# A change to a kernel

A Trainium2 kernel in raw Bass. Each change is traced through the code before it is run; then its result is given, and at the end why.

## The inputs

From the reference program:

~~~python
kernel_name = 'mk_recurrent_d2_jaxref_r4_1934f0'
~~~

The reference program's inputs, by name, type and shape:

~~~text
L0_attn_x: float32 [8, 512, 256]
L0_attn_w_qkv: float32 [768, 256]
L0_attn_w_out: float32 [256, 256]
L0_ffn_w_gate: int32 [768, 256]
L0_ffn_w_up: int32 [768, 256]
L0_ffn_w_down: int32 [256, 768]
L1_attn_in_proj_w: float32 [256, 768]
L1_attn_in_proj_b: float32 [768]
L1_attn_short_w: float32 [256, 1, 3]
L1_attn_short_b: float32 [256]
L1_attn_fw1: float32 [1, 64]
L1_attn_fb1: float32 [64]
L1_attn_fw2: float32 [64, 128]
L1_attn_fb2: float32 [128]
L1_attn_fw3: float32 [128, 512]
L1_attn_fb3: float32 [512]
L1_attn_out_w: float32 [256, 256]
L1_attn_out_b: float32 [256]
L1_ffn_wg1: float32 [256, 64]
L1_ffn_bg1: float32 [64]
L1_ffn_wg2: float32 [64, 40]
L1_ffn_bg2: float32 [40]
L1_ffn_We: float32 [20, 256, 256]
L1_ffn_be: float32 [20, 256]
~~~

## The kernel

This version passes the check below. Parts that the changes do not touch are left out, as marked.

~~~python
import math
import numpy as np
import concourse.bass as bass
from concourse import mybir
from contextlib import ExitStack
F32 = mybir.dt.float32
F32R = mybir.dt.float32r
F16 = mybir.dt.float16
I32 = mybir.dt.int32
U32 = mybir.dt.uint32
ALU = mybir.AluOpType
ACT = mybir.ActivationFunctionType
AX = mybir.AxisListType
P = 128
B, T, C = 8, 512, 256
# ... lines 16 to 27 left out
NE, TOPK = 20, 2
NBLK = B * T * TOPK // P + NE
CAP = B * T
NROWS = NE * CAP
FQ = 512
NQ = FQ // P
HI, LO = 0, 1
# ... lines 35 to 38 left out
PAIRS = ((HI, HI), (HI, LO), (LO, HI))
Q_PARTS, K_PARTS = zip(*PAIRS)
def at_least(eng, sem, value):
    if isinstance(value, int) and value <= 0:
        return
    eng.wait_ge(sem, value)
def program(nc, x, wqkvT, woutT, wguT, wdT, wg1, bg1, wg2, bg2, winT, bin_, short, wo2, bo2, fw1, fb1, fw2, fb2,
# ... lines 46 to 49 left out
    slots_in = nc.dram_tensor("slots_in", (NROWS, C), F32, kind="Internal").ap()
    slots_out = nc.dram_tensor("slots_out", (NBLK * P, C), F32, kind="Internal").ap()
    ctx = ExitStack()
    with ctx:
        sem = lambda name: ctx.enter_context(nc.semaphore(name))
# ... lines 55 to 60 left out
        def keep(name, shape, dt=F32):
            off = cursor[0]
            cursor[0] += size(shape, dt)
            return nc.alloc_sbuf_tensor_at(name, shape, dt, offset=off)
# ... lines 65 to 91 left out
        before = keep("before", [P, P], F16)
        ones16 = keep("ones16", [P, P], F16)
        ident16 = keep("ident16", [P, P], F16)
        mask16 = keep("mask16", [P, P], F16)
        Wqkv_at = cursor[0]
        Wqkv = keep("Wqkv", [P, 2, CC, 3 * C], F32R)
        xin_at = cursor[0]
        xin = keep("xin", [P, NT, C])
        xn_at = cursor[0]
        xn = keep("xn", [P, NT, C])
        Wgu_at = cursor[0]
        Wgu = keep("Wgu", [P, CC, 2 * FF], F32R)
        Wd_at = cursor[0]
        Wd = keep("Wd", [P, NF, C], F32R)
        xnT_at = cursor[0]
        xnT = keep("xnT", [P, 2, CC, T], F32R)
        qs_at = cursor[0]
        qs = keep("qs", [KS, NH, T], F32R)
        ks = keep("ks", [KS, NH, T], F32R)
        V_at = cursor[0]
        V = keep("V", [P, NT, NH, 2 * HD])
        G = keep("G", [P, NT, C])
        xres = keep("xres", [P, NT, C])
        (qhl, khl), e1 = share(("qhl", [P, 2, 2, T], F32R), ("khl", [P, 2, 2, T], F32R))
        (OT, On), e2 = share(("OT", [P, NG, T], F32), ("On", [P, NT, C], F32))
        cursor[0] = max(e1, e2)
        xn2T_at = cursor[0]
        (xn2T,), _ = share(("xn2T", [P, 2, CC, T], F32R))
        (OnT,), _ = share(("OnT", [P, CC, T], F32))
        cursor[0] += size([P, 2, CC, T], F32R)
        hgT = keep("hgT", [P, T])
        Wout = keep("Wout", [P, CC, C])
        Wg1 = keep("Wg1", [P, 2, CC, P], F32R)
        Wg2 = keep("Wg2", [HG, NE])
        bg1c = keep("bg1c", [P, 1])
        bg2b = keep("bg2b", [P, NE])
        neghalf = keep("neghalf", [P, NT])
        lg = keep("lg", [P, NT, NE])
        lge = keep("lge", [P, NT, NE])
        small = keep("small", [P, 4, NT])
        top8 = keep("top8", [P, NT, 8])
        idx8 = keep("idx8", [P, NT, 8], U32)
        stats2 = keep("stats2", [P, NT, 6])
        mv2 = keep("mv2", [P, NT, 2])
        veps2 = keep("veps2", [P, NT])
        rstd2 = keep("rstd2", [P, NT])
# ... lines 138 to 143 stand in the diff
        mv = keep("mv", [P, NT, 2])
        veps = keep("veps", [P, NT])
        rstd = keep("rstd", [P, NT])
        early_at = cursor[0]
        mrow = keep("mrow", [2 * GH * NT, P])
        stats = keep("stats", [P, NT, 6])
        wes_at = cursor[0]
        (PT,), e1 = share(("PT", [P, 2, GH, 1280], F32))
        (sil, h32, h), e2 = share(("sil", [P, 2, T], F32), ("h32", [P, 2, T], F32), ("h", [P, NF, 2, T], F32R))
        assert 4 * T * (4 + 2 * FIRST_HALF) <= 4 * GH * 1280
        (st_qkv, st_gu, st_d, st_g1), e3 = share(
            ("st_qkv", [P, CC, 3 * C], F32), ("st_gu", [P, CC, 2 * FF], I32),
            ("st_d", [P, NF, C], I32), ("st_g1", [P, CC, P], F32))
        cursor[0] = max(e1, e2, e3)
        assert cursor[0] <= nc.sbuf_usable_end
        cursor[0] = Wqkv_at
        fw1s = keep("fw1s", [1, 64]); posr = keep("posr", [1, T]); fb1c = keep("fb1c", [64, 1])
        fw2s = keep("fw2s", [64, P]); fb2c = keep("fb2c", [P, 1]); fw3s = keep("fw3s", [P, C])
        fb3b = keep("fb3b", [P, C]); st_f = keep("st_f", [P, 2, FQ]); h1s = keep("h1s", [64, T])
        assert cursor[0] <= xin_at
        HN = at("HN", [P, 2, 2, C], Wqkv_at)
        tmp = at("tmp", [P, 4, 2 * C], Wqkv_at + size([P, 2, 2, C], F32))
        h2s = at("h2s", [P, T], xin_at)
        cursor[0] = xin_at + size([P, T], F32)
        ones = keep("ones", [P, P])
        per = keep("per", [P, 12, NE])
        peri = keep("peri", [P, 2, NE], I32)
        assert cursor[0] <= xn_at
        Zf = at("Zf", [P, NT, C], xn_at)
        cursor[0] = xn_at
        spread = keep("spread", [P, 2, NBLK])
        col = keep("col", [P, 4])
        tmq = at("tmq", [P, 4, 2 * C], xin_at)
        Fwd = at("Fwd", [P, 2, 2, FQ], Wgu_at, F32R)
        HA = at("HA", [P, 2, 2, C], Wgu_at + size(Fwd.shape, F32))
        HB = at("HB", [P, 2, 2, C], Wd_at)
        Wo2 = at("Wo2", [P, CC, C], Wd_at + size(HB.shape, F32))
        v2 = at("v2", [P, 2, NT, C], xnT_at, F32R)
        cursor[0] = xnT_at
        look = keep("look", [P, B * NT * TOPK, NE])
        row_last = keep("row_last", [P, B, NT, TOPK])
        row_more = keep("row_more", [P, B, NT, TOPK])
        assert cursor[0] <= qs_at
# ... lines 187 to 192 left out
        st_i = keep("st_i", [P, NQ, FQ])
# ... lines 194 to 196 left out
        Inv = keep("Inv", [P, 2, NQ, FQ], F32R)
# ... lines 198 to 206 left out
        AHEAD, RING, HALF = 12, 6, 3
        xb = at("xb", [P, AHEAD, C], blocks_at)
# ... lines 209 to 224 left out
        block_row = keep("block_row", [P, NBLK], I32)
# ... lines 226 to 232 left out
        def f(ap):
            return ap.bitcast(F32)
# ... lines 235 to 241 left out
        t_hi = sem("t_hi"); t_lo = sem("t_lo"); f_ps = sem("f_ps"); f_sb = sem("f_sb")
# ... lines 243 to 289 left out
        def back_whole(pe, b):
            pe.wait_ge(U["z_lo"], 2 * b + 1)
            at_least(pe, U["o_sb"], 2 * b)
            for m in range(CC):
                products(pe, PS[:, 6 + m, :], lambda i, c: Zs[:, i, 0, c, P * m:P * m + P],
                         lambda j, c: Inv[:, j, c, :], NQ, stop=False)
        def back_mixed(pe, b):
            pe.wait_ge(U["z_lo"], 2 * (b + 1))
            for m in range(CC):
                n = 0
                for c in range(NQ):
                    for i, j in PAIRS:
                        n += 1
                        last = pe.matmul(PS[:, 6 + m, T // 2:T], Zs[:, i, 1, c, P * m:P * m + P],
                                         Inv[:, j, c, 0:T // 2], start=False, stop=n == 3 * NQ,
# ... lines 305 to 332 left out
        def split_v_high(act, b):
            act.wait_ge(U["tr"], b + 1)
            at_least(act, U["vf_ps"], 4 * b)
            act.activation(v2[:, HI, :, :].rearrange("p (a t) c -> p a (t c)", a=2), PS[:, 4:6, :], ACT.Copy
# ... lines 337 to 343 left out
                               PS[:, n, :], ACT.Copy).then_inc(U["vf_sb"], 1)
        def split_z_high(act, b, z):
            if z == 0:
                act.wait_ge(U["dstep"], ND * b + 6)
                at_least(act, U["y_ps"], 2 * b)
            else:
                act.wait_ge(U["dstep"], ND * (b + 1))
            act.activation(Zs[:, HI, z, :, :], Z[:, z, :, :], ACT.Copy).then_inc(U["z_hi"], 1)
        def short_filter(dve, b):
            for k in (1, 2):
                for m in range(CC):
                    if k == 1:
                        dve.wait_ge(U["conv0"], 2 * b + m + 1)
                        at_least(dve, U["tr"], b)
                    else:
                        dve.wait_ge(U["conv"], 4 * b + m + 1)
                    if k == 2:
                        dve.wait_ge(U["vx_sb"], 4 * b + 2)
                        dve.wait_ge(U["edges"], 2 if b > 0 else 1)
                    dve.scalar_tensor_tensor(out=cv[:, 2 - k, m, :], in0=vt[:, m, k:k + T],
                                             scalar=shortc[:, m, k:k + 1],
                                             in1=cv[:, k - 1, m, :], op0=ALU.mult, op1=ALU.add
                                             ).then_inc(U["conv"], 1)
        def split_v_low(dve, b):
            dve.wait_ge(U["v2_hi"], b + 1)
            dve.tensor_tensor(v2[:, LO, :, :].rearrange("p (a t) c -> p a (t c)", a=2), PS[:, 4:6, :],
                              f(v2[:, HI, :, :]).rearrange("p (a t) c -> p a (t c)", a=2), ALU.subtract
                              ).then_inc(U["v2_lo"], 1)
        def split_z_low(dve, b, z):
            dve.wait_ge(U["z_hi"], 2 * b + z + 1)
            dve.tensor_tensor(Zs[:, LO, z, :, :], Z[:, z, :, :], f(Zs[:, HI, z, :, :]), ALU.subtract
                              ).then_inc(U["z_lo"], 1)
        def with_filter(dve, b, part):
            def step(ins):
                ins.then_inc(U["dstep"], 1)
            def done(n):
                dve.wait_ge(U["dstep"], ND * b + n)
            flat = lambda ap: ap.rearrange("p q c -> p (q c)")
            re = lambda h_: flat(Vf[:, h_, 0:2, :])
            im = lambda h_: flat(Vf[:, h_, 2:4, :])
            tb = lambda t_, h_: flat(t_[:, h_, :, :])
            def mul(at, a_, b_):
                step(dve.tensor_tensor(at, a_, b_, ALU.mult))
# ... lines 387 to 392 stand in the diff
                mul(t[1], im(0), tb(HB, 0))
                mul(t[2], re(0), tb(HB, 0))
            if part == 1:
                mul(t[3], im(0), tb(HN, 0))
                done(2)
                step(dve.tensor_tensor(flat(Z[:, 0, 0:2, :]), t[0], t[1], ALU.subtract))
                done(4)
                step(dve.tensor_tensor(flat(Z[:, 0, 2:4, :]), t[2], t[3], ALU.add))
            if part == 2:
                mul(q[0], re(0), tb(HA, 1))
                mul(q[1], im(0), tb(HB, 1))
                mul(q[2], re(0), tb(HB, 1))
            if part == 3:
                mul(q[3], im(0), tb(HN, 1))
                dve.wait_ge(U["vf_sb"], 4 * b + 4)
                done(6)
                mul(t[0], re(1), tb(HA, 0))
                mul(t[1], im(1), tb(HB, 0))
            if part == 4:
                mul(t[2], re(1), tb(HB, 0))
                mul(t[3], im(1), tb(HN, 0))
                done(10)
                step(dve.tensor_tensor(q[0], q[0], q[1], ALU.subtract))
            if part == 5:
                step(dve.tensor_tensor(q[2], q[2], q[3], ALU.add))
                done(14)
                step(dve.tensor_tensor(t[0], t[0], t[1], ALU.subtract))
                step(dve.tensor_tensor(t[2], t[2], t[3], ALU.add))
            if part == 6:
                done(17)
                at_least(dve, U["s_ps"], 2 * b)
                step(dve.tensor_tensor(flat(Z[:, 1, 0:2, :]), q[0], t[0], ALU.add))
                done(18)
                step(dve.tensor_tensor(flat(Z[:, 1, 2:4, :]), q[2], t[2], ALU.add))
        FILTER_PARTS = 7
        def filtered(dve, b):
            for part in range(FILTER_PARTS):
                with_filter(dve, b, part)
                if part == 2:
                    split_z_low(dve, b, 0)
        def gated(dve, b):
            for m in range(CC):
                dve.wait_ge(U["y_ps"], 2 * b + m + 1)
# ... lines 436 to 465 left out
        names = """x_in ln_var ln_std ln_done tx xnT_hi xnT_lo qk_ps qk_hi qk_lo v_ps v_sb
            gu_ps silu_sb h32_sb h_hi h_lo h_lo_last down_ps g_sb ln2_var ln2_std ln2_done cnt counted counts_in ranked sent t2 xn2T_hi xn2T_lo hg_ps hg_sb
            lg_ps lg_in lge_sb x1_out xn2T_out xres_in unit maxed m_parts mt mrow_sb m_in st_ps
            exped masked pv ot_sb otr rinv_sb on_sb ont ont_0 ont_1 op y_sb x1_sb step spare_clear"""
        S = {n: sem("s_" + n) for n in names.split()}
# ... lines 471 to 497 left out
        def route_step(dve, b, n, ins, wait=True):
# ... lines 499 to 522 left out
        def send(pool, t, k):
            pool.indirect_dma_start(slots_in, bass.IndirectOffsetOnAxis(
                rows_now[:, t, k:k + 1], axis=0), xn2[:, t, :], None
                ).then_inc(S["sent"], 16)
        with nc.Block() as block:
            @block.sync
            def _(sp):
# ... lines 530 to 576 left out
                def load_convolution():
# ... lines 578 to 582 left out
                    sp.dma_start(st_i[:, :, :], idft_c.rearrange("(c p) n -> p c n", p=P)).then_inc(U["inv_in"], 16)
# ... lines 584 to 643 left out
            @block.tensor
            def _(pe):
# ... lines 646 to 683 left out
                def gate_up(b, tiles, halves=range(2)):
                    for i in tiles:
# ... lines 686 to 703 left out
                        for half in halves:
                            o = FF * half + P * i
                            last = split_products(PS[:, bank + half, :],
                                                  lambda i_, c: Wgu[:, c, o:o + P],
                                                  lambda j, c: xnT[:, j, c, :], pairs=((HI, HI), (HI, LO)))
                            last.then_inc(S["gu_ps"], 1)
                def down(b, first):
                    for t in range(NT):
# ... lines 712 to 718 left out
                        for i in range(NF):
# ... lines 720 to 725 left out
                            for part in (HI, LO):
                                ins = pe.matmul(PS[:, t // 2, C * (t % 2):C * (t % 2) + C],
                                                 h[:, i, part, P * t:P * t + P], Wd[:, i, :],
                                                 start=(i == 0 and part == HI), stop=(i == NF - 1 and part == LO))
# ... lines 730 to 750 left out
                def counts(b, bank):
                    pe.wait_ge(S["cnt"], b + 1)
                    of = lambda t, n: cnt[:, t:t + n, :].rearrange("p t e -> p (t e)")
                    pe.matmul(PS[:, bank, 0:NE * NT], before[:, :], of(0, NT), start=True, stop=False, skip_group_check=True)
# ... lines 755 to 772 left out
                def filter_spectrum(half, part):
                    if half == 0 and part == 0:
                        pe.wait_ge(S["mrow_sb"], NG * B)
                        pe.wait_ge(f_lo, 1)
                        pe.wait_ge(t_lo, 1)
                    transform_part(pe, v2, 0, half, part, f_ps)
                def unit(b, g, u):
# ... lines 780 to 799 left out
                    places, _ = scores_of_unit(slot, u)
# ... lines 801 to 816 left out
                def transposed_scores(b, g, j):
# ... lines 818 to 823 left out
                    for n, piece in enumerate(PIECES):
                        if hd > 0:
                            pe.wait_ge(S["exped"], 48 * b + 3 * (hd - 1) + n + 1)
                        for kt, col, _ in piece:
# ... lines 828 to 947 left out
                pe.wait_ge(t_lo, 2)
# ... lines 949 to 963 left out
            @block.scalar
            def _(act):
                def split_x(b):
                    act.wait_ge(S["tx"], b + 1)
                    at_least(act, S["gu_ps"], 2 * NF * b)
                    act.activation(xnT[:, HI, :, :], PS[:, 4:6, :], ACT.Copy).then_inc(S["xnT_hi"], 1)
                def split_qk(b):
                    for m in range(4):
# ... lines 972 to 976 left out
                        act.activation(dst[:, m // 2, HI, :], PS[:, m % 2, :], ACT.Copy).then_inc(S["qk_hi"], 1)
# ... lines 978 to 995 left out
                def hidden(b, i):
# ... lines 997 to 999 left out
                    act.activation(h[:, i, HI, :], h32[:, i % 2, :], ACT.Copy).then_inc(S["h_hi"], 1)
# ... lines 1001 to 1011 left out
                def split_x1(b):
                    act.wait_ge(S["t2"], b + 1)
                    act.wait_ge(S["op"], 2 * (b + 1))
                    act.activation(xn2T[:, HI, :, :], PS[:, 2:4, :], ACT.Copy).then_inc(S["xn2T_hi"], 1)
                def route_hidden(b):
                    act.wait_ge(S["hg_ps"], b + 1)
                    act.activation(hgT[:, :], PS[:, 7, :], ACT.Gelu, bias=bg1c[:, 0:1]).then_inc(S["hg_sb"], 1)
# ... lines 1019 to 1052 left out
                def filter_hidden():
                    act.wait_ge(f_ps, 1)
                    act.activation(h1s[:, :], PS[0:64, 0, :], ACT.Gelu, bias=fb1c[:, 0:1]).then_inc(f_sb, 1)
                    act.wait_ge(f_ps, 2)
                    act.activation(h2s[:, :], PS[:, 1, :], ACT.Gelu, bias=fb2c[:, 0:1]).then_inc(f_sb, 1)
                def filter_high():
                    act.wait_ge(f_cf, 1)
                    act.activation(v2[:, HI, :, :], Zf[:, :, :], ACT.Copy).then_inc(f_hi, 1)
# ... lines 1061 to 1075 left out
                def sequence(b, first=False, last=False):
# ... lines 1077 to 1080 left out
                    if last:
                        act.wait_ge(m_in, 16 * 8)
                        act.activation(Fwd[:, HI, :, :], st_f[:, :, :], ACT.Copy).then_inc(t_hi, 1)
                    if last:
                        filter_hidden()
                    if not last:
                        split_qk(b + 1)
                    if not first:
                        route_hidden(b - 1)
                    if last:
                        filter_high()
                    attention(b, first, last)
                    if not last:
                        hidden(b + 1, 0)
                        hidden(b + 1, 1)
                        keep_v(b + 1)
                    if last:
                        act.wait_ge(U["win_in"], 16 * 3)
                        act.activation(Win[:, HI, :, :], st_win[:, :, :], ACT.Copy).then_inc(t_hi, 1)
                    split_output(b)
                    if not last:
                        silu_of_gate(b + 1, 2)
                        hidden(b + 1, 2)
                act.wait_ge(qkv_in, 16)
                act.activation(Wqkv[:, HI, :, :], st_qkv[:, :, :], ACT.Copy).then_inc(qkv_hi, 1)
                split_x(0)
                act.wait_ge(d_in, 16)
                act.activation(Wd[:, :, :], st_d[:, :, :], ACT.Copy).then_inc(d_sb, 1)
                split_qk(0)
                act.wait_ge(g1_in, 16)
                act.activation(Wg1[:, HI, :, :], st_g1[:, :, :], ACT.Copy).then_inc(g1_hi, 1)
                act.wait_ge(ident_in, 16)
                act.activation(ident16[:, :], ident[:, :], ACT.Copy).then_inc(id16, 1)
                for i in range(EARLY):
                    if i == 0:
                        act.wait_ge(gu_sb, 1)
                        act.wait_ge(qkv_lo, 1)
                        act.wait_ge(g1_lo, 1)
                    silu_of_gate(0, i)
                    hidden(0, i)
                act.wait_ge(v_ones, 1)
                act.wait_ge(rest_in, REST)
                keep_v(0)
                sequence(0, first=True)
                with act.Fori(1, B - 1) as b:
                    sequence(b)
                sequence(B - 1, last=True)
                act.wait_ge(U["inv_in"], 16)
# ... lines 1129 to 1134 stand in the diff
                route_exps(B - 1)
                projected(act, 0, (3,))
                next_rows_T(act, 1)
                split_v_high(act, 0)
                transformed(act, 0)
            @block.vector
            def _(dve):
                NORM_X = (xin, stats, mv, veps, rstd, xn, "ln_var", "ln_std", "ln_done")
                NORM_X1 = (xres, stats2, mv2, veps2, rstd2, xn2, "ln2_var", "ln2_std", "ln2_done")
                def norm_stats(b, norm):
                    src, st, _, _, _, _, var_sem, _, _ = norm
                    if norm is NORM_X:
                        dve.wait_ge(S["x_in"], 16 * (b + 1))
                    else:
                        dve.wait_ge(S["x1_sb"], b + 1)
                    for t in range(NT):
                        last = dve.bn_stats(st[:, t, :], src[:, t, :])
                    last.then_inc(S[var_sem], 1)
                def norm_variance(b, norm):
                    _, st, m_, ve, _, _, var_sem, _, _ = norm
                    dve.wait_ge(S[var_sem], 3 * b + 1)
                    dve.memset(idle_v[:, 0:1], 0.0)
                    for t in range(NT):
                        last = dve.bn_aggr(m_[:, t, :], st[:, t, :])
                    last.then_inc(S[var_sem], 1)
                    dve.wait_ge(S[var_sem], 3 * b + 2)
                    dve.tensor_scalar(ve[:, :], m_[:, :, 1], EPS, None, ALU.add).then_inc(S[var_sem], 1)
                def norm_rows(b, norm):
                    src, _, m_, _, rs, dst, _, std_sem, done_sem = norm
                    if norm is NORM_X:
                        at_least(dve, S["tx"], b)
                    dve.wait_ge(S[std_sem], b + 1)
                    for t in range(NT):
                        dve.tensor_scalar(dst[:, t, :], src[:, t, :], m_[:, t, 0:1], rs[:, t:t + 1],
                                          ALU.subtract, ALU.mult).then_inc(S[done_sem], 1)
                def norm(b, which):
                    norm_stats(b, which)
                    norm_variance(b, which)
                    norm_rows(b, which)
                def split_x(b):
                    dve.wait_ge(S["xnT_hi"], b + 1)
                    dve.tensor_tensor(xnT[:, LO, :, :], PS[:, 4:6, :], f(xnT[:, HI, :, :]), ALU.subtract
                                      ).then_inc(S["xnT_lo"], 1)
                def split_qk(b, tiles):
                    for m in tiles:
                        dve.wait_ge(S["qk_hi"], 4 * b + m + 1)
                        dst = khl if m % 2 else qhl
                        dve.tensor_tensor(dst[:, m // 2, LO, :], PS[:, m % 2, :], f(dst[:, m // 2, HI, :]),
                                          ALU.subtract).then_inc(S["qk_lo"], 1)
# ... lines 1184 to 1192 left out
                def last_hidden_low(b):
                    dve.wait_ge(S["h_hi"], NF * (b + 1))
                    dve.tensor_tensor(h[:, NF - 1, LO, :], h32[:, (NF - 1) % 2, :], f(h[:, NF - 1, HI, :]), ALU.subtract
                                      ).then_inc(S["h_lo_last"], 1)
                def route_logits(b):
# ... lines 1198 to 1202 left out
                    dve.tensor_tensor(lg[:, :, :], lg[:, :, :],
                                      small[:, 0, :].unsqueeze(2).to_broadcast([P, NT, NE]),
                                      ALU.subtract).then_inc(S["lg_in"], 1)
# ... lines 1206 to 1232 left out
                def maxima(b, g, u):
# ... lines 1234 to 1238 left out
                    _, all_of = scores_of_unit(slot, u)
                    dve.tensor_reduce(out=Mneg[:, 0, qt, heads[0]:heads[-1] + 1], in_=all_of, op=ALU.max, axis=AX.X,
                                      negate=True).then_inc(S["maxed"], 1)
                def parts_of_maxima(b, g):
# ... lines 1243 to 1247 left out
                    dve.tensor_copy(by_tile(HI), f(Mhi[:, :, :]))
                    dve.tensor_tensor(by_tile(LO), Mneg[:, 0, :, :], f(Mhi[:, :, :]), ALU.subtract
# ... lines 1250 to 1262 left out
                def filter_low():
                    dve.wait_ge(f_hi, 1)
                    dve.tensor_tensor(v2[:, LO, :, :], Zf[:, :, :], f(v2[:, HI, :, :]), ALU.subtract
# ... lines 1266 to 1321 left out
                def sequence(b, first=False, last=False, ahead=True):
# ... lines 1323 to 1351 left out
                    if not first:
                        dve.wait_ge(S["sent"], 128 * b)
                def split_x1(b):
                    dve.wait_ge(S["xn2T_hi"], b + 1)
                    dve.tensor_tensor(xn2T[:, LO, :, :], PS[:, 2:4, :], f(xn2T[:, HI, :, :]), ALU.subtract
                                      ).then_inc(S["xn2T_lo"], 1)
                def block_tables():
# ... lines 1359 to 1363 left out
                    step(dve.tensor_tensor(per[:, 3, :], next_row[:, :], first_row[:, :], ALU.subtract))
# ... lines 1365 to 1377 left out
                    step(dve.tensor_tensor(col[:, 1:2], tile_col[:, 0:1], col[:, 1:2], ALU.subtract))
# ... lines 1379 to 1384 left out
                    step(dve.tensor_tensor(per[:, 8, 0:NE - 1], last_start[:, 1:NE], last_start[:, 0:NE - 1],
                                           ALU.subtract))
# ... lines 1387 to 1393 left out
                    step(dve.tensor_tensor(per[:, 6, :], per[:, a, :], per[:, 0, :], ALU.subtract))
# ... lines 1395 to 1397 left out
                    dve.scalar_tensor_tensor(out=more[:, :], in0=per[:, 0, :], scalar=float(P), in1=per[:, 7, :],
                                             op0=ALU.mult, op1=ALU.subtract)
# ... lines 1400 to 1403 left out
                    dve.tensor_copy(block_row[:, :], PS[:, 4, 128:128 + NBLK])
# ... lines 1405 to 1411 left out
                dve.tensor_tensor(Wqkv[:, LO, :, :], st_qkv[:, :, :], f(Wqkv[:, HI, :, :]), ALU.subtract
# ... lines 1413 to 1422 left out
                dve.tensor_tensor(Wg1[:, LO, :, :], st_g1[:, :, :], f(Wg1[:, HI, :, :]), ALU.subtract
# ... lines 1424 to 1445 left out
            @block.gpsimd
            def _(pool):
                def power(b, ve, rs, var_sem, std_sem):
                    pool.wait_ge(S[var_sem], 3 * b + 3)
                    pool.tensor_tensor(rs[:, :], ve[:, :], neghalf[:, :], ALU.pow).then_inc(S[std_sem], 1)
                def hidden_low(b, i):
                    pool.wait_ge(S["h_hi"], NF * b + i + 1)
                    pool.tensor_tensor(h[:, i, LO, :], h32[:, i % 2, :], f(h[:, i, HI, :]), ALU.subtract
                                       ).then_inc(S["h_lo"], 1)
                def masks(b, ahead):
                    for g in range(NG):
                        if g == NG - 1 and ahead:
                            power(b + 2, veps, rstd, "ln_var", "ln_std")
                        for j in range(GH):
                            pool.wait_ge(S["exped"], 48 * b + 3 * (GH * g + j + 1))
                            pool.tensor_tensor(idle_p[:, GH * g + j:GH * g + j + 1], neghalf[:, 0:1],
                                               neghalf[:, 0:1], ALU.mult)
# ... lines 1463 to 1469 left out
                def sequence(b, first=False, last=False, ahead=True):
# ... lines 1471 to 1474 left out
                    if last:
                        pool.wait_ge(t_hi, 1)
                        pool.tensor_tensor(Fwd[:, LO, :, :], st_f[:, :, :], f(Fwd[:, HI, :, :]), ALU.subtract
                                           ).then_inc(t_lo, 1)
# ... lines 1479 to 1484 left out
                    if not first:
                        pool.wait_ge(S["spare_clear"], 16)
                        pool.wait_ge(S["ranked"], b)
                        pool.wait_ge(S["ln2_done"], NT * b)
                        pool.tensor_tensor(idle_v[:, 1:2], neghalf[:, 0:1], neghalf[:, 0:1], ALU.mult)
                        for k in range(2):
                            send(pool, 0, k)
                    if not last:
                        hidden_low(b + 1, 0)
                        hidden_low(b + 1, 1)
                    if not first:
                        for t in range(1, NT):
                            for k in range(2):
                                send(pool, t, k)
                    if not last:
                        hidden_low(b + 1, 2)
                pool.memset(neghalf[:, :], -0.5)
                pool.memset(mask16[:, :], 0.0).then_inc(w_ms, 1)
                pool.memset(ones16[:, :], 1.0).then_inc(w_ms, 1)
                pool.wait_ge(w_ms, 2)
                pool.affine_select(out=before[:, :], in_=ones16[:, :], compare_op=ALU.is_gt, fill=0.0, base=0,
                                   pattern=[[1, P]], channel_multiplier=-1)
                pool.affine_select(out=mask16[:, :], in_=mask16[:, :], compare_op=ALU.is_ge, fill=MASK, base=0,
                                   pattern=[[-1, P]], channel_multiplier=1).then_inc(w_ms, 1)
                for g in range(NG):
                    if g == 2:
                        power(0, veps, rstd, "ln_var", "ln_std")
                    pool.memset(f(ks[:, GH * g:GH * g + GH, :]), 0.0).then_inc(k_zero, 1)
                pool.memset(V[:, :, :, :], 1.0).then_inc(v_ones, 1)
                pool.wait_ge(k_zero, NG)
                pool.wait_ge(v_ones, 1)
                for g in range(NG):
                    pool.memset(f(ks[M0:M0 + 2, GH * g:GH * g + GH, :]), 1.0).then_inc(k_set, 1)
                pool.wait_ge(k_set, NG)
                for i in range(EARLY):
                    hidden_low(0, i)
                power(1, veps, rstd, "ln_var", "ln_std")
                sequence(0, first=True)
                with pool.Fori(1, B - 2) as b:
                    sequence(b)
                sequence(B - 2, ahead=False)
                sequence(B - 1, last=True, ahead=False)
                pool.wait_ge(t_hi, 2)
# ... lines 1528 to 1535 stand in the diff
                for t in range(NT):
                    for k in range(TOPK):
                        send(pool, t, k)
        xb_in = [sem(f"xb_in{h_}") for h_ in range(AHEAD // HALF)]
        yb_out = [sem(f"yb_out{h_}") for h_ in range(2)]
        transposed = sem("e_tr_of")
        NI = NBLK // RING
        POS_PARTS = 8
        def pos_in_blocks(dve, part):
            def step(n, ins):
                ins.then_inc(U["look"], 1)
                dve.wait_ge(U["look"], n)
            flat = lambda ap: ap.rearrange("p b t k -> p (b t k)")
            by_expert = lambda ap: ap.unsqueeze(2).to_broadcast([P, B * NT * TOPK, NE])
            of_expert = lambda ap: ap.unsqueeze(1).to_broadcast([P, B * NT * TOPK, NE])
            tables = ((shift, chosen), (last_start, row_last), (more, row_more))
            if part == 0:
                step(1, dve.tensor_tensor(look[:, :, :], of_expert(ramp[:, 0:NE]), by_expert(flat(chosen[:, :, :, :])),
                                          ALU.is_equal))
            elif part < 7:
                n = (part - 1) // 2
                table, of_row = tables[n]
                if part % 2:
                    step(part + 1, dve.tensor_tensor(look2[:, :, :], look[:, :, :], of_expert(table[:, :]), ALU.mult))
                else:
                    step(part + 1, dve.tensor_reduce(out=flat(of_row[:, :, :, :]), in_=look2[:, :, :], op=ALU.add,
                                                     axis=AX.X))
            else:
                rows = flat(row_in[:, :, :, :])
                step(8, dve.tensor_tensor(flat(row_last[:, :, :, :]), rows, flat(row_last[:, :, :, :]), ALU.is_ge))
                step(9, dve.tensor_tensor(flat(row_more[:, :, :, :]), flat(row_more[:, :, :, :]),
                                          flat(row_last[:, :, :, :]), ALU.mult))
                step(10, dve.tensor_tensor(flat(chosen[:, :, :, :]), flat(row_more[:, :, :, :]),
                                           flat(chosen[:, :, :, :]), ALU.subtract))
# ... lines 1570 to 1577 stand in the diff
        W = {n: sem("e_" + n + "_of") for n in "xT out kept".split()}
        def in_turns(eng, before, turn):
            before()
            for i in range(NI):
                turn(i, last=i == NI - 1)
# ... lines 1583 to 1591 stand in the diff
                for h_ in range(2):
                    sp.wait_ge(yb_out[h_], 16 * NI)
            @block.tensor
            def _(pe):
                def transposes(i, u):
                    n = RING * i + u
                    if n % HALF == 0:
                        pe.wait_ge(xb_in[n % AHEAD // HALF], 16 * HALF * (n // AHEAD + 1))
                    at_least(pe, W["xT"], RING * i + u - HALF + 1)
                    for c in range(CC):
                        last = pe.transpose(PS[:, u % HALF, P * c:P * c + P], xb[:, n % AHEAD, P * c:P * c + P],
                                            ident[:, :])
                    last.then_inc(transposed, 1)
                def expert_of(block):
                    return pe.value_load(block_expert[0:1, bass.ds(block, 1)], min_val=0, max_val=NE - 1)
                def turn(i, last=False):
                    nonlocal expert
                    for u in range(RING):
                        if not last or u + 2 < RING:
                            transposes(i, u + 2)
                        pe.wait_ge(W["xT"], RING * i + u + 1)
                        at_least(pe, W["kept"], RING * i + u - HALF + 1)
                        for c in range(CC):
                            ins = pe.matmul(PS[:, HALF + u % HALF, 0:C], xbT[:, u, c, :],
                                            Wes[:, bass.ds(expert, 1), c, :].rearrange("p o n -> p (o n)"),
                                            start=c == 0, stop=c == CC - 1)
                            if c == 0 and not (last and u + 1 == RING):
                                following = expert_of(RING * i + u + 1)
                        ins.then_inc(W["out"], 1)
                        expert = following
                def before():
                    transposes(0, 0)
                    transposes(0, 1)
                    pe.wait_ge(w_e, 16 * CC * NE // 4)
                expert = expert_of(0)
                in_turns(pe, before, turn)
            @block.scalar
            def _(act):
                def turn(i, last=False):
                    for u in range(RING):
                        act.wait_ge(transposed, RING * i + u + 1)
                        at_least(act, W["out"], RING * (i - 1) + u + 1)
                        act.activation(xbT[:, u, :, :].rearrange("p c k -> p (c k)"), PS[:, u % HALF, 0:C],
                                       ACT.Copy).then_inc(W["xT"], 1)
                        if u % HALF == HALF - 1 and RING * i + u >= RING - 1:
                            store(RING * i + u - HALF)
                def store(n):
                    h_ = n // HALF
# ... lines 1640 to 1647 stand in the diff
                    for u in range(RING):
                        expert = dve.value_load(block_expert[0:1, bass.ds(RING * i + u, 1)], min_val=0, max_val=NE - 1)
                        dve.wait_ge(W["out"], RING * i + u + 1)
                        if u % HALF == 0:
                            at_least(dve, yb_out[u // HALF], 16 * i)
                        dve.tensor_tensor(yb[:, u, :], PS[:, HALF + u % HALF, 0:C], bes[:, bass.ds(expert * C, C)],
                                          ALU.add).then_inc(W["kept"], 1)
                        if u == 1 and 1 <= i <= FILTER_PARTS:
                            with_filter(dve, 0, i - 1)
                        if u == 4 and 2 <= i < 2 + POS_PARTS:
                            pos_in_blocks(dve, i - 2)
                def before():
                    dve.wait_ge(b_in, 16)
                in_turns(dve, before, turn)
        cursor[0] = wes_at
        yg = keep("yg", [P, 2, TOPK, NT, C])
        acc = keep("acc", [P, 2, NT, C])
        sg = keep("sg", [P, 2, NT, C])
        x1b = keep("x1b", [P, 2, NT, C])
        assert cursor[0] <= nc.sbuf_usable_end
        X = {n: sem("x_" + n) for n in "idle prem acc_sb sg_sb prod out_sb".split()}
        for n in ("x1_in", "got", "stored"):
            X[n] = [sem(f"x_{n}{e}") for e in range(2)]
        def load_x1(sp, n):
            sp.dma_start(x1b[:, n % 2, :, :], x1_rows[n].rearrange("(t p) d -> p t d", p=P)
                         ).then_inc(X["x1_in"][n % 2], 16)
        def gate(n, t, k):
            return gates[:, NT * n + t, k:k + 1]
        def first_choice(act, n):
            act.wait_ge(X["got"][n % 2], 128 * (n // 2 + 1))
            at_least(act, X["out_sb"], n - 1)
            for t in range(NT):
                last = act.activation(acc[:, n % 2, t, :], yg[:, n % 2, 0, t, :], ACT.Identity, scale=gate(n, t, 0))
            last.then_inc(X["prem"], 1)
        def silu_of_mixture(act, n):
            act.wait_ge(X["acc_sb"], n + 1)
            at_least(act, X["stored"][n % 2], 16 * (n // 2))
            act.activation(sg[:, n % 2, :, :], acc[:, n % 2, :, :], ACT.Silu).then_inc(X["sg_sb"], 1)
        def second_choice(dve, n):
            dve.wait_ge(X["prem"], n + 1)
            dve.wait_ge(X["got"][n % 2], 128 * (n // 2 + 1))
            for t in range(NT):
# ... lines 1690 to 1702 left out
        with nc.Block() as block:
            @block.sync
            def _(sp):
                load_x1(sp, 0)
                load_x1(sp, 1)
                for n in range(B):
                    sp.wait_ge(X["out_sb"], n + 1)
                    sp.dma_start(out[n].rearrange("(t p) d -> p t d", p=P), sg[:, n % 2, :, :]
                                 ).then_inc(X["stored"][n % 2], 16)
                    if n + 2 < B:
                        load_x1(sp, n + 2)
                for e in range(2):
                    sp.wait_ge(X["stored"][e], 16 * B // 2)
            @block.tensor
            def _(pe):
                for b in range(B):
                    pe_turn(pe, b)
            @block.scalar
            def _(act):
                for b in range(B):
                    last = b == B - 1
                    split_z_high(act, b, 0)
                    if not last:
                        projected(act, b + 1, (0, 1))
                        first_tap(act, b + 1)
                        projected(act, b + 1, (2,))
                    split_z_high(act, b, 1)
                    if not last:
                        projected(act, b + 1, (3,))
                        if b + 2 < B:
                            next_rows_T(act, b + 2)
                        split_v_high(act, b + 1)
                    first_choice(act, b)
                    if not last:
                        transformed(act, b + 1)
                    silu_of_mixture(act, b)
            @block.vector
            def _(dve):
                for b in range(B):
                    last = b == B - 1
                    if b == 0:
                        split_z_low(dve, b, 0)
                    else:
                        filtered(dve, b)
                        branch_out(dve, b - 1)
                    if not last:
                        short_filter(dve, b + 1)
                        split_z_low(dve, b, 1)
                        if b > 0:
                            result_rows(dve, b - 1)
                        split_v_low(dve, b + 1)
                        gated(dve, b)
                    else:
                        split_z_low(dve, b, 1)
                        result_rows(dve, b - 1)
                    second_choice(dve, b)
                    if last:
                        gated(dve, b)
                        branch_out(dve, b)
                        result_rows(dve, b)
            @block.gpsimd
            def _(pool):
                pool.memset(vt[:, :, 0:1], 0.0)
                pool.memset(vt[:, :, T + 1:T + 2], 0.0).then_inc(U["edges"], 1)
                for n in range(B):
                    at_least(pool, X["acc_sb"], n - 1)
                    at_least(pool, X["idle"], n)
                    pool.tensor_tensor(idle_q[:, 3:4], ramp_col[:, :], ramp_col[:, :], ALU.mult
                                       ).then_inc(X["idle"], 1)
                    for k in range(TOPK):
                        for t in range(NT):
                            pool.indirect_dma_start(yg[:, n % 2, k, t, :], None, slots_out,
                                                    bass.IndirectOffsetOnAxis(pos[:, n, t, k:k + 1], axis=0)
                                                    ).then_inc(X["got"][n % 2], 16)
# ... lines 1777 to 1823 left out
~~~

## The check

Each version is built for the chip and then run in the instruction-level simulator with its race detector on. The run must end, and the outputs must be finite and agree with the reference within bounds. A version can fail by a data race, a semaphore race, a deadlock, NaN or inf, wrong values, a read of memory that it has not written, or a refusal by the build. The simulator fills memory that was never written with NaN and refuses most reads of bytes that still belong to an earlier tile.

## Change 1, to the kernel above

~~~diff
--- before.py
+++ after.py
@@ -138,6 +138,7 @@
         rinv = keep("rinv", [P, NT, NH])
         idle_p = keep("idle_p", [P, NH])
         idle_v = keep("idle_v", [P, 2])
+        idle_a = keep("idle_a", [P, 1])
         Mneg = keep("Mneg", [P, 1, NT, GH])
         Mhi = keep("Mhi", [P, NT, GH], F32R)
         Mparts = keep("Mparts", [P, 2, GH, NT])
@@ -387,6 +388,8 @@
             t = [tmp[:, n, :] for n in range(4)]
             q = [tmq[:, n, :] for n in range(4)]
             if part == 0:
+                if b == 0:
+                    dve.wait_ge(t_lo, 3)
                 dve.wait_ge(U["vf_sb"], 4 * b + 2)
                 at_least(dve, U["z_lo"], 2 * b)
                 mul(t[0], re(0), tb(HA, 0))
@@ -1129,6 +1132,7 @@
                 act.activation(Inv[:, HI, :, :], st_i[:, :, :], ACT.Copy).then_inc(t_hi, 1)
                 projected(act, 0, (0, 1))
                 first_tap(act, 0)
+                act.activation(idle_a[:, :], neghalf[:, 0:1], ACT.Gelu)
                 split_x1(B - 1)
                 projected(act, 0, (2,))
                 route_hidden(B - 1)
@@ -1528,8 +1532,6 @@
                 pool.tensor_tensor(Win[:, LO, :, :], st_win[:, :, :], f(Win[:, HI, :, :]), ALU.subtract
                                    ).then_inc(t_lo, 1)
                 power(B - 1, veps2, rstd2, "ln2_var", "ln2_std")
-                pool.wait_ge(t_hi, 3)
-                pool.tensor_tensor(Inv[:, LO, :, :], st_i[:, :, :], f(Inv[:, HI, :, :]), ALU.subtract)
                 pool.wait_ge(S["ranked"], B)
                 pool.wait_ge(S["ln2_done"], NT * B)
                 pool.tensor_tensor(idle_v[:, 1:2], neghalf[:, 0:1], neghalf[:, 0:1], ALU.mult)
@@ -1570,8 +1572,9 @@
                 dve.tensor_tensor(flat(pos[:, :, :, :]), rows, flat(chosen[:, :, :, :]), ALU.add)
         def half_rows(ap, n):
             return ap.rearrange("(j k p) d -> j p k d", p=P, k=HALF)[n]
-        def load_block(sp, block, after=0):
-            row = sp.value_load(block_row[0:1, block:block + 1], min_val=0, max_val=NROWS - P)
+        def row_of_block(eng, block):
+            return eng.value_load(block_row[0:1, block:block + 1], min_val=0, max_val=NROWS - P)
+        def load_block(sp, block, row, after=0):
             at_least(sp, transposed, after)
             sp.dma_start(xb[:, block % AHEAD, :], slots_in[bass.ds(row, P), :]
                          ).then_inc(xb_in[block % AHEAD // HALF], 16)
@@ -1583,9 +1586,13 @@
         with nc.Block() as block:
             @block.sync
             def _(sp):
+                first_rows = {n: row_of_block(sp, n) for n in (0, 2)}
                 sp.wait_ge(S["sent"], 128 * B)
                 for n in range(NBLK):
-                    load_block(sp, n, after=n - AHEAD + 1)
+                    if n == 1:
+                        continue
+                    row = first_rows[n] if n in first_rows else row_of_block(sp, n)
+                    load_block(sp, n, row, after=n - AHEAD + 1)
                     if n == AHEAD:
                         sp.dma_start(bo2b[:, :], bo2.partition_broadcast(P)).then_inc(U["wo_in"], 16)
                 sp.wait_ge(U["wo_in"], 32)
@@ -1640,8 +1647,16 @@
                     act.wait_ge(W["kept"], n + 1)
                     act.dma_start(half_rows(slots_out, h_), yb[:, HALF * (h_ % 2):HALF * (h_ % 2) + HALF, :]
                                   ).then_inc(yb_out[h_ % 2], 16)
-                in_turns(act, lambda: None, turn)
+                def before():
+                    row = row_of_block(act, 1)
+                    act.wait_ge(S["sent"], 128 * B)
+                    load_block(act, 1, row)
+                in_turns(act, before, turn)
                 store(NBLK - 1)
+            @block.gpsimd
+            def _(pool):
+                pool.tensor_tensor(Inv[:, LO, :, :], st_i[:, :, :], f(Inv[:, HI, :, :]), ALU.subtract
+                                   ).then_inc(t_lo, 1)
             @block.vector
             def _(dve):
                 def turn(i, last=False):
~~~

### Trace

1. The hunks in order.
 - A new permanent tile `idle_a` [P,1] before `Mneg` moves later addresses by one small entry.
 - `with_filter` part 0 at `b == 0` gains `dve.wait_ge(t_lo, 3)`.
 - ACT gains a Gelu from `neghalf[:, 0:1]` into `idle_a` after `first_tap(act, 0)`.
 - Pool loses `wait_ge(t_hi, 3)` and the `Inv[:, LO]` subtraction in the first block.
 - `load_block` takes `row` as an argument; `row_of_block(eng, block)` is split out.
 - SP reads rows 0 and 2 before the `sent` wait and skips block 1.
 - ACT loads block 1 in its `before()`; a new gpsimd section of the second block writes `Inv[:, LO]` and increments `t_lo`.

2. `idle_a`. Its size is 4 bytes per partition, plus any padding in `size`. `bg1c` is also [P,1], so the shape is an accepted one. The total cannot be formed, since lines 65 to 91 are left out, and the growth is tiny. Later tiles have 4-byte elements; a shift by a multiple of 4 bytes keeps the element alignment the Trainium skill asks for (SBUF page). The name is written once and never read.

3. The dummy Gelu. Who writes `neghalf` before ACT reads it? `pool.memset(neghalf[:, :], -0.5)` is the first Pool instruction. ACT waits for `v_ones`, raised by a later Pool memset, and between them Pool itself does `pool.wait_ge(w_ms, 2)`. Each Q7 core runs its own share in order, and completion of the V memset needs all eight cores, so the earlier memset is complete on each. No printed line rewrites `neghalf`; `power(B - 1, ...)` still needs its value. Gelu is already used by `route_hidden`. Omitting the bias is the form `ACT.Silu` uses in `silu_of_mixture`. Output and input are SBUF F32, which ACT may access.

4. Removal in the first block. The wait that goes is `t_hi >= 3`, meaning Inv HI is done. What follows on Pool is `ranked >= B`, `ln2_done >= NT*B`, the `idle_v` write and 8 sends. These read `rows_now` and `xn2`, guarded by their own two waits; none reads Inv or `st_i`. So the sends lose no ordering they need; they may only start earlier.

5. Inputs of the moved subtraction. Does Pool see Inv HI and `st_i`? ACT waits for `inv_in` 16 and writes Inv HI with `then_inc(t_hi, 1)` in the first block. The moved instruction sits in the second `nc.Block()`. The kernel already rests on the block boundary: SP's `value_load` of `block_row` follows a DVE copy in the first block with only `sent` between, and `sent` says nothing about DVE's `block_tables`. Likewise the old Inv LO write had no increment and PE reads `Inv[:, j, c, :]` in the third block. So the boundary orders engines, and Inv HI to Pool is ordered. Operands are three SBUF tiles of 4*512 elements, legal for Pool; no PSUM is touched.

6. `t_lo` counts. Fwd LO gives 1, Win LO gives 2, and the new one gives 3. All come from Pool in order. PE waits for 1 and 2 in the first block; DVE waits for 3 in the second. Could 3 be met early? Only three printed increments exist, so it means Inv LO is done. Could it hang? Pool's section has no wait, and DVE reaches it at `i == 1, u == 1` through `with_filter(dve, 0, 0)`. It is reached once, since in the third block `filtered` starts at b = 1. That closes it.

7. Who writes bytes of `st_i` while Pool reads it in the second block? Before, the read finished in the first block. Z products come in parts 1 and later, after part 0's wait on 3 in the same DVE stream. `tmp` lies in Wqkv: 4096 + 8192 = 12288 bytes, the size of Wqkv, 2*2*768*4. `tmq` lies at `xin_at`, also after the wait; `pos_in_blocks` begins at `i == 2`, also after it. `xb`, `xbT` and `yb` are written earlier, from the start. Their offsets against `st_i` depend on lines 187 to 206, left out. No printed line puts them on the same bytes, and `Inv` and `st_i` are separate `keep`s. This stays an unshown risk.

8. Block 1 on ACT. `xb_in[0]` gets 16 each for blocks 0 and 2 from SP and 16 for block 1 from ACT. PE's first `transposes(0, 0)` waits for 16*3*(0+1) = 48. Can another increment fill that? Block 12 is the next user, and its load waits for `transposed >= 1`, which PE raises only after the 48 is met. So 48 means all three landed, whatever their queue order; the DMA page's warning on shared semaphores bites only when a later DMA can add early, and here none can. Block 13 waits for `transposed >= 2` and writes slot 1; block 83 waits for 72. These are unchanged.

9. Data for block 1. ACT waits for `sent >= 128*B` = 1024 = 8*8*16, the full count, before its DMA, so slots_in is complete. Its `row` comes from `block_row` through the boundary, as do `first_rows` on SP. Holding rows 0 and 2 keeps two more values alive on SP, which is small.

10. Deadlock on ACT? Its `before()` needs only `sent`, complete once Pool's first-block DMAs land. Then turn 0 waits for `transposed >= 1`, which needs blocks 0 to 2: two from SP, one already issued by ACT. No cycle appears. SP's `continue` skips n = 1 alone; `n == AHEAD` still loads `bo2b`.

11. Later consumers. Inv LO is read by `back_whole` and `back_mixed` in third-block PE turns, behind the boundary and also behind DVE's wait. Pool's third-block memsets follow in its own stream.

12. Weighing. The riskiest new access is Pool's late read of `st_i` beside second-block writers; DVE's writers are closed by `dve.wait_ge(t_lo, 3)`, and the xb family has no printed overlap. The shared `xb_in[0]` closes with the total of 48. No certain fault was met, so a pass is forecast, with the left-out layout as the residual doubt.

Verdict before the run: it passes the check (chance of passing: 77 in 100).

### Result

The version passed the check. It also gave the right result on a Trainium2 chip.

## Why change 1 passed

A near version failed with a data race:

~~~text
RaceCondition: Single-core race (core 0)
WRITE(Z_158) without proper synchronization with prior op READ(st_i_153) which is Pool instruction #537, but this WRITE is only synchronized with Pool instructions through #536.
Prior Instruction I-9216 :  PL TensorTensor out=[dt.float32r@Inv_156_set+2048:[[4096, 128], [1, 2048]]] in=[dt.float32@st_i_153_set:[[2048, 128], [1, 2048]], dt.float32@Inv_156_set:[[4096, 128], [1, 2048]]] op=AluOpType.subtract 
[cut]
~~~

From that version to this one:

~~~diff
--- before.py
+++ after.py
@@ -389,4 +389,6 @@
             q = [tmq[:, n, :] for n in range(4)]
             if part == 0:
+                if b == 0:
+                    dve.wait_ge(t_lo, 3)
                 dve.wait_ge(U["vf_sb"], 4 * b + 2)
                 at_least(dve, U["z_lo"], 2 * b)
@@ -1654,5 +1656,6 @@
             @block.gpsimd
             def _(pool):
-                pool.tensor_tensor(Inv[:, LO, :, :], st_i[:, :, :], f(Inv[:, HI, :, :]), ALU.subtract)
+                pool.tensor_tensor(Inv[:, LO, :, :], st_i[:, :, :], f(Inv[:, HI, :, :]), ALU.subtract
+                                   ).then_inc(t_lo, 1)
             @block.vector
             def _(dve):
~~~

The edit could most easily have broken at the bytes of `st_i`. Pool's `tensor_tensor(Inv[:, LO, :, :], st_i[:, :, :], ...)` now runs in the second block, where DVE runs `with_filter(dve, 0, i - 1)`. The near version's message shows that `Z` and `st_i` share bytes: a WRITE to `Z_158` was unordered against a READ of `st_i_153` by Pool instruction #537, the TensorTensor I-9216. The writer was synchronized with Pool only through #536.

That version's Pool line had no increment and DVE had no wait. The passing version has both: `.then_inc(t_lo, 1)` on the subtraction, and `if b == 0: dve.wait_ge(t_lo, 3)` in part 0. Parts 1 and 6, which write `Z`, follow part 0 on the same DVE stream, so the wait covers them. The printed increments of `t_lo` are the Fwd, Win and Inv LO subtractions, so 3 means the last is complete.

The message, cut as it is here, does not show the writing instruction. The rule, from the message: a write to bytes that an earlier instruction reads needs an order against that instruction. The block boundary orders nothing between two engines inside one block.

The trace in hindsight. The forecast was right. Steps 6 and 7 decided it: the count of 3 on `t_lo` and the part 0 wait that stands before every `Z` write. Recounted: NBLK is 64 + 20 = 84, `xb_in[0]` needs 16*3 = 48, `sent` reaches 8*8*16 = 1024, and Wqkv holds 4096 + 8192 = 12288 bytes.

Step 7 rested on left-out lines: the message shows that `Z` does lie on `st_i`, which its wait covers. Its doubt about `xb`, `xbT` and `yb` against `st_i` is settled for the simulator by the pass; the chip run gave the right result. Step 2's unformed space total is settled by the build.

To carry over. When a read is moved to a later block, look for every writer on another engine in that block that may share its bytes, and check that such a writer's stream waits, at the full count, for a semaphore that shows the moved instruction complete.
